# A change to a kernel

A Trainium2 kernel in Tile. Each change is traced through the code before it is run; then its result is given, and at the end why.

## The inputs

From the reference program:

~~~python
kernel_name = 'mk_conv_preact_d2_conv_nchw768_32eb48'
~~~

The reference program's inputs, by name, type and shape:

~~~text
x: float32 [2, 768, 64, 64]
L0_conv_in_proj_w: float32 [1536, 768]
L0_conv_conv_w: float32 [1536, 1, 3, 3]
L0_conv_conv_b: float32 [1536]
L0_conv_x_proj_w: float32 [56, 1536]
L0_conv_dt_w: float32 [1, 1536, 48]
L0_conv_dt_b: float32 [1, 1536]
L0_conv_A_log: float32 [1, 1536, 4]
L0_conv_D_param: float32 [1, 1536]
L0_conv_ln_g: float32 [1536]
L0_conv_ln_b: float32 [1536]
L0_conv_out_proj_w: float32 [768, 1536]
L1_conv_W_qkv: float32 [768, 768]
L1_conv_W_out: float32 [768, 768]
L1_conv_temp: float32 [12, 1]
~~~

## The kernel

This version passes the check below.

~~~python
from contextlib import ExitStack
import concourse.bass as bass
import concourse.tile as tile
from concourse import mybir
from concourse._compat import with_exitstack
F32 = mybir.dt.float32
AF = mybir.ActivationFunctionType
ALU = mybir.AluOpType
AX = mybir.AxisListType
PSUM = bass.MemoryType.PSUM
DRAM = bass.MemoryType.DRAM
P = 128
NB, DM, H, W = 2, 768, 64, 64
L = H * W
DI = 2 * DM
R = DM // 16
NS = 4
RX = R + 2 * NS
KM = DM // P
KI = DI // P
G = 32
GC = DM // G
HEADS = 12
HD = DM // HEADS
EPS = 1e-5
TR = 8
TL = TR * W
NT = H // TR
NI = NB * NT
NQ0 = NI * KI
QL = 512
NQ = L // QL
NBLK = L // P
PC_W, PC_A, PC_D, PC_CB, PC_DB, PC_G, PC_B, PC_N = 0, 9, 13, 14, 15, 16, 17, 18
EXPLN_SET = "natural_log_exp_and_others"
SILU_SET = "silu_and_others"
SOFTPLUS_SET = "softplus"
PE_TAPS = ((1, 7), (1, 3, 7))
DVE_TAPS = ((0, 2, 3, 5, 6, 8), (0, 2, 5, 6, 8))
AHEAD = 15
BEHIND = 12
XD2 = 64
XM = XD2 + R
def group_norm_stats(nc, pool, ps_tile, mv, gavg, gsel, mean, rstd):
    def group_average(src, dst):
        pg = ps_tile("pg")
        for k in range(KM):
            nc.tensor.matmul(pg[:G, 0:1], gavg[:, k, :], src[:, k : k + 1], start=(k == 0), stop=(k == KM - 1))
        gs = pool.tile([G, 1], F32, tag="gn_g", name="gs")
        nc.vector.tensor_copy(gs, pg[:G, 0:1])
        pb = ps_tile("pb")
        for k in range(KM):
            nc.tensor.matmul(pb[:, k : k + 1], gsel[:, k, :], gs, start=True, stop=True)
        nc.vector.tensor_copy(dst, pb[:, :KM])
    cm = pool.tile([P, KM], F32, tag="gn_cm", name="cm")
    nc.vector.tensor_copy(cm, mv[:, :, 0])
    group_average(cm, mean)
    d = pool.tile([P, KM], F32, tag="gn_d", name="d")
    nc.vector.tensor_sub(d, cm, mean)
    nc.vector.tensor_mul(d, d, d)
    nc.vector.tensor_add(d, d, mv[:, :, 1])
    var = pool.tile([P, KM], F32, tag="gn_var", name="var")
    group_average(d, var)
    nc.vector.tensor_scalar_add(var, var, EPS)
    sd = pool.tile([P, KM], F32, tag="gn_sd", name="sd")
    nc.scalar.activation(sd, var, AF.Sqrt)
    nc.vector.reciprocal(rstd, sd)
@with_exitstack
def layer0(ctx, tc, nc, consts, x, in_wP, xp_wP, dt_wP, out_wT, pc_in, comb_in, pick_in, xsum_in, gavg_in, gsel_in, wo_dr, bc_dr, x1, stats1):
    ident, ones, eps_c = consts
    wp = ctx.enter_context(tc.tile_pool(name="l0w", bufs=1))
    pc = wp.tile([P, KI, PC_N], F32, name="pc")
    nc.sync.dma_start(pc, pc_in)
    comb = wp.tile([P, 2, P], F32, name="comb")
    nc.sync.dma_start(comb, comb_in)
    xsum = wp.tile([P, XM], F32, name="xsum")
    nc.sync.dma_start(xsum, xsum_in)
    pick = wp.tile([2, P + 1], F32, name="pick")
    nc.sync.dma_start(pick, pick_in)
    xp_w = wp.tile([P, KI, XD2], F32, name="xp_w")
    dt_w = wp.tile([XM, KI // 2, P], F32, name="dt_w")
    neg_a = wp.tile([P, KI, NS], F32, name="neg_a")
    bias_o = wp.tile([P, KM], F32, name="bias_o")
    xscale = [wp.tile([P, KM], F32, name=f"xscale{b}") for b in range(NB)]
    xbias = [wp.tile([P, KM], F32, name=f"xbias{b}") for b in range(NB)]
    xv = [x[b].rearrange("(k p) h w -> p k (h w)", p=P) for b in range(NB)]
    gp = ctx.enter_context(tc.tile_pool(name="l0gn", bufs=1))
    st_in = [gp.tile([P, KM, L // 512, 6], F32, name="st_in")] * NB
    mv_in = [gp.tile([P, KM, 2], F32, name=f"mv_in{b}") for b in range(NB)]
    xs_bufs = [wp.tile([P, TR + 2, W + 2], F32, name=f"xs{j}") for j in range(2)]
    carry = [wp.tile([P, 2, W], F32, name=f"carry{c}") for c in range(KI)]
    state = [wp.tile([P, NS], F32, name=f"state{c}") for c in range(KI)]
    zst = wp.tile([P, NS], F32, name="zst")
    nc.gpsimd.memset(zst, 0.0)
    for xs in xs_bufs:
        nc.gpsimd.memset(xs, 0.0)
    for c in range(KI):
        nc.gpsimd.memset(carry[c][:, 0, :], 0.0)
    xd = wp.tile([XM, TL], F32, name="xd")
    rs = wp.tile([P, TL], F32, name="rs")
    xin = ctx.enter_context(tc.tile_pool(name="l0x", bufs=9))
    slots = ctx.enter_context(tc.tile_pool(name="l0u", bufs=AHEAD + BEHIND + 9))
    wst = ctx.enter_context(tc.tile_pool(name="l0s", bufs=5))
    wk = ctx.enter_context(tc.tile_pool(name="l0wk", bufs=2))
    psA = ctx.enter_context(tc.tile_pool(name="l0_psa", bufs=1, space=PSUM))
    psC = ctx.enter_context(tc.tile_pool(name="l0_psc", bufs=1, space=PSUM))
    psZ = ctx.enter_context(tc.tile_pool(name="l0_psz", bufs=1, space=PSUM))
    psX = ctx.enter_context(tc.tile_pool(name="l0_psx", bufs=1, space=PSUM))
    psO = ctx.enter_context(tc.tile_pool(name="l0_pso", bufs=1, space=PSUM))
    psS = ctx.enter_context(tc.tile_pool(name="l0_pss", bufs=1, space=PSUM))
    acc = psC.tile([P, 512], F32, tag="acc", name="acc_mark")
    nc.tensor.matmul(acc, ident, xs_bufs[0][:, :TR, :W], start=True, stop=True)
    pieces = {}
    def gn_load(b, v):
        k, h = divmod(v, L // 512)
        if b == 0:
            pieces[b, v] = slots.tile([P, 512], F32, tag="u", name=f"xg{b}_{v}")
        else:
            tag, bufs = (("delta", 3), ("sq", 3), ("o", 2))[v % 8 // 3]
            pieces[b, v] = wk.tile([P, 512], F32, tag=tag, name=f"xg{b}_{v}", bufs=bufs)
        nc.sync.dma_start(pieces[b, v], xv[b][:, k, h * 512 : (h + 1) * 512])
    def gn_piece(b, v):
        k, h = divmod(v, L // 512)
        nc.vector.bn_stats(st_in[b][:, k, h, :], pieces.pop((b, v)))
    def gn_finish(b):
        for k in range(KM):
            nc.vector.bn_aggr(mv_in[b][:, k, :], st_in[b][:, k, :, :])
        gavg = wst.tile([P, KM, G], F32, tag="w", name=f"gavg{b}")
        nc.sync.dma_start(gavg, gavg_in)
        gsel = wst.tile([G, KM, P], F32, tag="w", name=f"gsel{b}")
        nc.sync.dma_start(gsel, gsel_in)
        mean = gp.tile([P, KM], F32, name=f"xmean{b}")
        group_norm_stats(
            nc, gp, lambda name: psZ.tile([P, 512], F32, tag="pz", name=f"{name}{b}"), mv_in[b], gavg, gsel, mean, xscale[b]
        )
        nc.vector.tensor_scalar_mul(stats1[b][:, :, 2 * NT], mv_in[b][:, :, 0], -1.0)
        nc.vector.tensor_mul(xbias[b], mean, xscale[b])
        nc.vector.tensor_scalar_mul(xbias[b], xbias[b], -1.0)
    HM = DM // 2
    def out_weights_load(sp):
        wg = sp.tile([P, KI, DM], F32, name="wg")
        for k in range(0, KI, 3):
            nc.sync.dma_start(wg[:, k : k + 3, :], out_wT[k * P : (k + 3) * P, :].rearrange("(k p) m -> p k m", p=P))
        return wg
    def out_weights(sp, wg):
        gb = psO.tile([P, 2, 512], F32, tag="po", name="pgb")
        for e in range(2):
            for k in range(KI):
                nc.tensor.matmul(
                    gb[:2, e, :HM], pc[:, k, PC_G : PC_B + 1], wg[:, k, e * HM : (e + 1) * HM], start=(k == 0), stop=(k == KI - 1)
                )
        rows = sp.tile([2, 2, HM], F32, name="gb_rows")
        nc.scalar.copy(rows, gb[:2, :, :HM])
        rv = rows.rearrange("r e m -> r (e m)")
        pb = psS.tile([P, 512], F32, tag="st", name="pbo")
        for m in range(KM):
            nc.tensor.matmul(pb[:, m : m + 1], rv[:, m * P : (m + 1) * P], pick[:, P : P + 1], start=True, stop=True)
        nc.scalar.copy(bias_o, pb[:, :KM])
        wm = psO.tile([P, 2, 512], F32, tag="po", name="pwm")
        for e in range(2):
            nc.tensor.matmul(wm[:, e, :HM], pick[:, :P], rows[:, e, :], start=True, stop=True)
        wmean = sp.tile([P, 2, HM], F32, name="wmean")
        nc.scalar.copy(wmean, wm[:, :, :HM])
        for k in range(KI):
            nc.gpsimd.tensor_scalar_mul(wg[:, k, :], wg[:, k, :], pc[:, k, PC_G : PC_G + 1])
            nc.gpsimd.tensor_sub(wg[:, k, :], wg[:, k, :], wmean.rearrange("p e m -> p (e m)"))
    def out_weights_store(wg, k):
        nc.sync.dma_start(
            wo_dr[:, k // 3, :, k % 3, :].rearrange("q p m -> p q m"), wg[:, k, :].rearrange("p (q m) -> p q m", m=2 * P)
        )
    us, deltas, dus, sqs = {}, {}, {}, {}
    xts, x0s, wis, wos, pas, accs, dgs, pxs, pzs, sts, pos, xrs, os_ = {}, {}, {}, {}, {}, {}, {}, {}, {}, {}, {}, {}, {}
    def where(n):
        i, c = divmod(n, KI)
        return i, c, i // NT, i % NT
    def load_x(i, k):
        b, t = divmod(i, NT)
        xt = xin.tile([P, TL], F32, tag="xt", name=f"xt{i}_{k}")
        n = min(TL, L - W - t * TL)
        nc.sync.dma_start(xt[:, :n], xv[b][:, k, W + t * TL : W + t * TL + n])
        if n < TL and b + 1 < NB:
            nc.sync.dma_start(xt[:, n:], xv[b + 1][:, k, : TL - n])
        xts[i, k] = xt
    def norm_x(i, k):
        b, t = divmod(i, NT)
        n = min(TL, L - W - t * TL)
        for bb, c in ((b, slice(0, n)), (b + 1, slice(n, TL))):
            if bb < NB and c.start < TL:
                nc.scalar.activation(
                    xts[i, k][:, c], xts[i, k][:, c], AF.Identity, bias=xbias[bb][:, k : k + 1], scale=xscale[bb][:, k : k + 1]
                )
    def load_wi(n):
        w = wst.tile([P, KM, P], F32, tag="w", name=f"wi{n}")
        nc.sync.dma_start(w, in_wP[n % KI])
        wis[n] = w
    def load_wo(g):
        r = g % KI
        w = wst.tile([P, 3, 2 * P], F32, tag="w", name=f"wo{g}")
        nc.sync.dma_start(w, wo_dr[r // 4, r % 4])
        wos[g] = w
    def row0(n):
        if n == 0:
            x0s[0] = wk.tile([P, KM, W], F32, tag="xr", name="x0", bufs=4)
            nc.sync.dma_start(x0s[0], xv[0][:, :, :W])
            for k in range(KM):
                nc.scalar.activation(
                    x0s[0][:, k, :], x0s[0][:, k, :], AF.Identity, bias=xbias[0][:, k : k + 1], scale=xscale[0][:, k : k + 1]
                )
        p0 = psZ.tile([P, 512], F32, tag="pz", name=f"pa0_{n}")
        for k in range(KM):
            nc.tensor.matmul(p0[:, :W], wis[n][:, k, :], x0s[0][:, k, :], start=(k == 0), stop=(k == KM - 1))
        nc.scalar.copy(carry[n][:, 1, :], p0[:, :W])
    def in_proj(n):
        i, c, b, t = where(n)
        nn = TL if t < NT - 1 or b + 1 < NB else TL - W
        w = wis.pop(n)
        pa = psA.tile([P, 512], F32, tag="psa", name=f"pa{n}")
        for k in range(KM):
            nc.tensor.matmul(pa[:, :nn], w[:, k, :], xts[i, k][:, :nn], start=(k == 0), stop=(k == KM - 1))
        pas[n] = pa
    def in_proj_evict(n):
        i, c, b, t = where(n)
        pa = pas.pop(n)
        xs = xs_bufs[n % 2]
        nr = TR if t < NT - 1 else TR - 1
        nc.scalar.copy(xs[:, 0:2, 1 : W + 1], carry[c])
        nc.scalar.copy(xs[:, 2 : 2 + nr, 1 : W + 1], pa[:, : nr * W].rearrange("p (h w) -> p h w", w=W))
        if t < NT - 1:
            nc.scalar.copy(carry[c], pa[:, (TR - 2) * W :].rearrange("p (h w) -> p h w", w=W))
        else:
            nc.vector.memset(xs[:, TR + 1, :], 0.0)
            if b + 1 < NB:
                nc.vector.memset(carry[c][:, 0, :], 0.0)
                nc.scalar.copy(carry[c][:, 1, :], pa[:, (TR - 1) * W :])
    def diag(a):
        c = a % KI
        taps = PE_TAPS[a % 2]
        dg = wk.tile([P, 3, P], F32, tag="dg", name=f"dg{a}")
        for q, j in enumerate(taps):
            nc.scalar.activation(dg[:, q, :], ident, AF.Copy, scale=pc[:, c, PC_W + j : PC_W + j + 1])
        dgs[a] = dg
    def tap_act(a):
        acc = psC.tile([P, 512], F32, tag="acc", name=f"acc{a}")
        nc.scalar.activation(
            acc.rearrange("p (h w) -> p h w", w=W), xs_bufs[a % 2][:, 1 : 1 + TR, 1 : 1 + W], AF.Copy,
            scale=pc[:, a % KI, PC_W + 4 : PC_W + 5],
        )
        accs[a] = acc
    def taps_pe(a):
        xs, dg = xs_bufs[a % 2], dgs.pop(a)
        taps = PE_TAPS[a % 2]
        for q, j in enumerate(taps):
            dy, dx = divmod(j, 3)
            nc.tensor.matmul(
                accs[a], dg[:, q, :], xs[:, dy : dy + TR, dx : dx + W], start=False, stop=(q == len(taps) - 1),
                skip_group_check=True,
            )
    def taps_dve(a):
        c = a % KI
        taps = DVE_TAPS[a % 2]
        xs, acc = xs_bufs[a % 2], accs.pop(a).rearrange("p (h w) -> p h w", w=W)
        u = slots.tile([P, TL], F32, tag="u", name=f"u{a}")
        us[a] = u
        for j in taps:
            dy, dx = divmod(j, 3)
            dst = u.rearrange("p (h w) -> p h w", w=W) if j == taps[-1] else acc
            nc.vector.scalar_tensor_tensor(
                dst, xs[:, dy : dy + TR, dx : dx + W], pc[:, c, PC_W + j : PC_W + j + 1], acc, ALU.mult, ALU.add
            )
    def silu(a):
        nc.scalar.activation(us[a], us[a], AF.Silu, bias=pc[:, a % KI, PC_CB : PC_CB + 1])
    def x_proj_pair(a):
        i, c, b, t = where(a)
        if c == 0:
            pxs[i] = psX.tile([P, 512], F32, tag="px", name=f"px{i}")
        for e in range(2):
            nc.tensor.matmul(
                pxs[i][e * XD2 : (e + 1) * XD2, :], xp_w[:, c + e, :], us[a + e], start=(c == 0), stop=(c == KI - 2)
            )
    def x_dbl(i):
        xe = wk.tile([P, TL], F32, tag="o", name=f"xe{i}")
        nc.scalar.copy(xe, pxs.pop(i))
        px = psX.tile([P, 512], F32, tag="px", name=f"pxs{i}")
        nc.tensor.matmul(px[:XM, :], xsum, xe, start=True, stop=True)
        nc.scalar.copy(xd, px[:XM, :])
        nc.sync.dma_start(bc_dr[i], xd[R : R + 2 * NS, :])
    def load_bc(i, h):
        nc.sync.dma_start(bc[:, h * NS : (h + 1) * NS, :], bc_dr[i][h * NS : (h + 1) * NS, :].partition_broadcast(P))
    def dt_pair(g):
        pz = psZ.tile([P, 2, 512], F32, tag="pz", name=f"pz{g}")
        for e in range(2):
            r = slice(e * XD2, e * XD2 + R)
            nc.tensor.matmul(pz[:, e, :], dt_w[r, (g % KI) // 2, :], xd[r, :], start=True, stop=True)
        pzs[g] = pz
    def softplus_pair(g):
        pz = pzs.pop(g)
        for e in range(2):
            deltas[g + e] = wk.tile([P, TL], F32, tag="delta", name=f"dl{g + e}", bufs=3)
            nc.scalar.activation(deltas[g + e], pz[:, e, :], AF.Softplus, bias=pc[:, (g + e) % KI, PC_DB : PC_DB + 1])
    def exps(g):
        c = g % KI
        for n in range(NS):
            nc.scalar.activation(das[g % 2][:, n, 1:], deltas[g], AF.Exp, scale=neg_a[:, c, n : n + 1])
    def du(g):
        dus[g] = wk.tile([P, TL], F32, tag="du", name=f"du{g}")
        nc.gpsimd.tensor_mul(dus[g], deltas.pop(g), us[g])
    def sum1(g):
        da = das[g % 2]
        nc.gpsimd.tensor_add(da[:, 0:2, 1:], da[:, 0:2, 1:], da[:, 2:4, 1:])
    def sum2(g):
        da = das[g % 2]
        nc.gpsimd.tensor_add(da[:, 0, 1:], da[:, 0, 1:], da[:, 1, 1:])
    def scan(g):
        i, c, b, t = where(g)
        nc.vector.tensor_mul(s[:, :, 1:], dus.pop(g).unsqueeze(1).to_broadcast([P, NS, TL]), bc[:, :NS, :])
        sf = s.rearrange("p n l -> p (n l)")
        nc.vector.tensor_tensor_scan(sf, das[g % 2].rearrange("p n l -> p (n l)"), sf, 0.0, ALU.mult, ALU.add)
    def state_in(g):
        i, c, b, t = where(g)
        nc.scalar.copy(s[:, :, 0], state[c] if t else zst)
    def times_c(g):
        nc.vector.tensor_mul(das[g % 2][:, :, 1:], s[:, :, 1:], bc[:, NS:, :])
    def state_out(g):
        i, c, b, t = where(g)
        if t < NT - 1:
            nc.scalar.copy(state[c], s[:, :, TL])
    def tail(g):
        nc.vector.scalar_tensor_tensor(
            us[g], us[g], pc[:, g % KI, PC_D : PC_D + 1], das[g % 2][:, 0, 1:], ALU.mult, ALU.add
        )
    def square(g):
        sqs[g] = wk.tile([P, TL], F32, tag="sq", name=f"sq{g}", bufs=3)
        nc.scalar.activation(sqs[g], us[g], AF.Square)
    def sums_pair(g):
        i, c, b, t = where(g)
        if c == 0:
            sts[i] = psS.tile([P, 512], F32, tag="st", name=f"st{i}")
        st = sts[i]
        for j in range(4):
            e = j % 2
            src = us[g + e] if j < 2 else sqs.pop(g + e)
            nc.tensor.matmul(st[32 * j : 32 * (j + 1), :], ones[:, :32], src, start=(c == 0), stop=(c == KI - 2))
    def norm_sums(i):
        pt = wk.tile([P, TL], F32, tag="sq", name=f"pt{i}", bufs=3)
        nc.scalar.copy(pt, sts.pop(i))
        sqs["pt"] = pt
    def norm_rs(i):
        pt = sqs.pop("pt")
        pm = psZ.tile([P, 2, 512], F32, tag="pz", name=f"pm{i}")
        for e in range(2):
            nc.tensor.matmul(pm[:, e, :], comb[:, e, :], pt, start=True, stop=True)
        mu2 = wk.tile([P, TL], F32, tag="sq", name=f"mu2_{i}", bufs=3)
        nc.scalar.activation(mu2, pm[:, 0, :], AF.Square)
        return pm, mu2
    def norm_rs2(i, pm, mu2):
        nc.vector.scalar_tensor_tensor(mu2, mu2, -1.0, pm[:, 1, :], ALU.mult, ALU.add)
        nc.vector.tensor_scalar_max(mu2, mu2, 0.0)
        nc.scalar.activation(rs, mu2, AF.Ln, bias=eps_c)
        nc.scalar.activation(rs, rs, AF.Exp, scale=-0.5)
    def load_xr(g):
        i, r = (g - BEHIND) // KI, g % KI
        b, t = divmod(i, NT)
        for e in range(2):
            m = 2 * (r // 4) + e
            xr = wk.tile([P, TL], F32, tag="xr", name=f"xr{i}_{m}", bufs=4)
            nc.sync.dma_start(xr, xv[b][:, m, t * TL : (t + 1) * TL])
            xrs[i, m] = xr
    def out_proj(g):
        i, r = (g - BEHIND) // KI, g % KI
        w = wos.pop(g)
        if r % 4 == 0:
            pos[0] = psO.tile([P, 2, 512], F32, tag="po", name=f"po{g}")
        po = pos[0]
        for kk in range(3):
            k = 3 * (r % 4) + kk
            for e in range(2):
                nc.tensor.matmul(
                    po[:, e, :], w[:, kk, e * P : (e + 1) * P], us[i * KI + k], start=(k == 0), stop=(k == KI - 1)
                )
            if r // 4 == 2:
                del us[i * KI + k]
    def out_evict(g):
        po = pos[0]
        for e in range(2):
            o = wk.tile([P, TL], F32, tag="o", name=f"o{g}_{e}")
            nc.vector.tensor_mul(o, po[:, e, :], rs)
            os_[e] = o
    def out_store(g):
        i, r = (g - 1 - BEHIND) // KI, (g - 1) % KI
        b, t = divmod(i, NT)
        for e in range(2):
            m = 2 * (r // 4) + e
            xr = xrs[i, m]
            nc.vector.scalar_tensor_tensor(xr, os_[e], bias_o[:, m : m + 1], xr, ALU.add, ALU.add)
            nc.sync.dma_start(x1[b][m * P : (m + 1) * P, t * TL : (t + 1) * TL], xr)
    def out_sums(g):
        i, r = (g - 3 - BEHIND) // KI, (g - 3) % KI
        b, t = divmod(i, NT)
        for e in range(2):
            m = 2 * (r // 4) + e
            xr = xrs.pop((i, m))
            for q, f in enumerate((AF.Identity, AF.Square)):
                nc.scalar.activation(
                    os_[e], xr, f, bias=stats1[b][:, m, 2 * NT : 2 * NT + 1], accum_out=stats1[b][:, m, q * NT + t : q * NT + t + 1]
                )
    N_PIECE = KM * (L // 512)
    PER_STEP = 3
    with tc.manual_schedule():
        for v in range(N_PIECE):
            gn_load(0, v)
            gn_piece(0, v)
        for k in range(KM):
            load_x(0, k)
        load_wi(0)
        nc.sync.dma_start(xp_w, xp_wP)
        nc.sync.dma_start(dt_w, dt_wP)
        gn_finish(0)
        for k in range(KM):
            norm_x(0, k)
        nc.scalar.activation(neg_a, pc[:, :, PC_A : PC_A + NS], AF.Exp)
        nc.scalar.mul(neg_a, neg_a, -1.0)
        def step(g, prep=None):
            a, n = g + AHEAD, g + AHEAD + 2
            v = n
            do_b, do_c = 0 <= g < NQ0, BEHIND <= g < NQ0 + BEHIND
            if n + 1 < NQ0:
                load_wi(n + 1)
            if BEHIND <= g + 1 < NQ0 + BEHIND:
                load_wo(g + 1)
            if do_c and g % 4 == 1:
                load_xr(g)
            if n < KI:
                row0(n)
            for q in range(v * PER_STEP, min((v + 1) * PER_STEP, N_PIECE)):
                gn_load(1, q)
            if g % 2 == 1 and 0 <= g + 1 < NQ0:
                dt_pair(g + 1)
            if n < NQ0:
                in_proj(n)
            if g % 2 == 1 and 0 <= g - 3 < NQ0:
                sums_pair(g - 3)
            if BEHIND < g <= NQ0 + BEHIND and (g - BEHIND) % 4 == 0:
                out_evict(g)
            if 0 <= a < NQ0:
                taps_dve(a)
            for q in range((v - 1) * PER_STEP, min(v * PER_STEP, N_PIECE)):
                if q >= 0:
                    gn_piece(1, q)
            if BEHIND + 2 < g and (g - BEHIND) % 4 == 2:
                out_sums(g)
            if 0 <= a + 1 < NQ0:
                diag(a + 1)
            do_silu = g % 4 == 1 and 0 < a <= NQ0
            do_soft = g % 2 == 1 and 0 <= g + 1 < NQ0
            if do_silu:
                nc.scalar.preload_act_table_set(SILU_SET)
                for q in range(4):
                    silu(a - 4 + q)
            if do_soft:
                nc.scalar.preload_act_table_set(SOFTPLUS_SET)
                softplus_pair(g + 1)
            if do_soft or do_silu:
                nc.scalar.preload_act_table_set(EXPLN_SET)
            if 0 <= a + 1 < NQ0:
                tap_act(a + 1)
            if n < NQ0:
                in_proj_evict(n)
                i, c, b, t = where(n)
                if i + 1 < NI:
                    for k in {6: [0], 7: [1], 8: [2], 11: [3, 4, 5]}.get(c, []):
                        load_x(i + 1, k)
                    for k in {8: [0], 9: [1], 10: [2], 11: [3, 4, 5]}.get(c, []):
                        norm_x(i + 1, k)
            if g % KI == 1 and BEHIND < g < NQ0 + BEHIND:
                norm_sums(g // KI - 1)
            rs_now = g % KI == 2 and BEHIND < g < NQ0 + BEHIND
            if rs_now:
                pm, mu2 = norm_rs(g // KI - 1)
            if 0 <= g - 1 < NQ0:
                sum1(g - 1)
            if do_b:
                du(g)
            if 0 <= g - 1 < NQ0:
                sum2(g - 1)
            if do_b:
                scan(g)
                if g % KI == KI - 1 and g + 1 < NQ0:
                    load_bc(g // KI + 1, 0)
            if rs_now:
                norm_rs2(g // KI - 1, pm, mu2)
            if 0 <= g - 1 < NQ0:
                tail(g - 1)
            if g == -1:
                load_bc(0, 0)
                load_bc(0, 1)
            if 0 <= g - 1 < NQ0:
                square(g - 1)
            if 0 <= g + 1 < NQ0:
                exps(g + 1)
            if do_b:
                state_out(g)
            if do_b:
                times_c(g)
                if g % KI == KI - 1 and g + 1 < NQ0:
                    load_bc(g // KI + 1, 1)
            if 0 <= g + 1 < NQ0:
                state_in(g + 1)
            if do_c:
                out_proj(g)
            if 0 <= a + 1 < NQ0:
                taps_pe(a + 1)
            if prep:
                prep()
            if do_silu:
                for q in range(0, 4, 2):
                    x_proj_pair(a - 4 + q)
            if g % KI == KI - 2 and 0 <= g // KI + 1 < NI:
                x_dbl(g // KI + 1)
            if BEHIND < g <= NQ0 + BEHIND and (g - BEHIND) % 4 == 0:
                out_store(g)
            if (v - 1) * PER_STEP == N_PIECE:
                gn_finish(1)
        with tc.tile_pool(name="l0st", bufs=1) as sp:
            wg = out_weights_load(sp)
            for g in range(-AHEAD - 2, -1):
                step(g, (lambda: out_weights(sp, wg)) if g == -AHEAD + 5 else None)
                if g >= -AHEAD + 7:
                    for k in ((g + AHEAD - 7) * 2, (g + AHEAD - 7) * 2 + 1):
                        if k < KI:
                            out_weights_store(wg, k)
        late = ctx.enter_context(tc.tile_pool(name="l0l", bufs=1))
        bc = late.tile([P, 2 * NS, TL], F32, name="bc")
        das = [late.tile([P, NS, TL + 1], F32, name=f"da{j}") for j in range(2)]
        for da in das:
            nc.gpsimd.memset(da[:, :, 0], 0.0)
        s = late.tile([P, NS, TL + 1], F32, name="s")
        for g in range(-1, NQ0 + BEHIND + 3):
            step(g)
@with_exitstack
def layer1(ctx, tc, nc, consts, x1, stats1, qkvT, woutT, temp_c, gavg_in, gsel_in, hcol_in, hsel_in, esel_in, out):
    ident, ones, eps_c = consts
    wp = ctx.enter_context(tc.tile_pool(name="l1w", bufs=1))
    slots = ctx.enter_context(tc.tile_pool(name="l1s", bufs=KM * NQ + 4))
    xin = ctx.enter_context(tc.tile_pool(name="l1x", bufs=2))
    wk = ctx.enter_context(tc.tile_pool(name="l1wk", bufs=2))
    psO = ctx.enter_context(tc.tile_pool(name="l1_pso", bufs=2, space=PSUM))
    psQ = ctx.enter_context(tc.tile_pool(name="l1_psq", bufs=2, space=PSUM))
    psT = ctx.enter_context(tc.tile_pool(name="l1_pst", bufs=2, space=PSUM))
    psB = ctx.enter_context(tc.tile_pool(name="l1_psb", bufs=2, space=PSUM))
    w_qkv = wp.tile([P, KM, DM], F32, name="w_qkv")
    nc.scalar.dma_start(w_qkv, qkvT.rearrange("(k p) m -> p k m", p=P))
    temp = wp.tile([P, KM], F32, name="temp")
    nc.scalar.dma_start(temp, temp_c)
    hcol = wp.tile([P, KM, 32], F32, name="hcol")
    nc.scalar.dma_start(hcol, hcol_in)
    hsel = wp.tile([P, HEADS], F32, name="hsel")
    nc.scalar.dma_start(hsel, hsel_in)
    esel = wp.tile([HEADS, KM, P], F32, name="esel")
    nc.scalar.dma_start(esel, esel_in)
    gavg = wp.tile([P, KM, G], F32, name="gavg")
    nc.scalar.dma_start(gavg, gavg_in)
    gsel = wp.tile([G, KM, P], F32, name="gsel")
    nc.scalar.dma_start(gsel, gsel_in)
    def pass1_setup(b):
        mv = wk.tile([P, KM, 2], F32, tag="mv", name=f"mv1_{b}")
        for q in range(2):
            nc.vector.tensor_reduce(mv[:, :, q], stats1[b][:, :, q * NT : (q + 1) * NT], AX.X, ALU.add)
        nc.vector.tensor_scalar_mul(mv, mv, 1.0 / L)
        sq = wk.tile([P, KM], F32, tag="msq", name=f"msq{b}")
        nc.vector.tensor_mul(sq, mv[:, :, 0], mv[:, :, 0])
        nc.vector.tensor_sub(mv[:, :, 1], mv[:, :, 1], sq)
        nc.vector.tensor_scalar_max(mv[:, :, 1], mv[:, :, 1], 0.0)
        nc.vector.tensor_sub(mv[:, :, 0], mv[:, :, 0], stats1[b][:, :, 2 * NT])
        mean = wk.tile([P, KM], F32, tag="mean", name=f"mean1_{b}")
        rstd = wk.tile([P, KM], F32, tag="rstd", name=f"rstd1_{b}")
        group_norm_stats(nc, wk, lambda name: psO.tile([P, 512], F32, tag="pso", name=name), mv, gavg, gsel, mean, rstd)
        ss = wk.tile([P, KM, NQ], F32, tag="ss", name=f"ss{b}")
        return dict(mean=mean, rstd=rstd, ss=ss, w=[[None] * NQ for _ in range(KM)])
    def load_x(b, j):
        xt = xin.tile([P, KM, QL], F32, tag="xt", name=f"x1t{b}_{j}")
        nc.sync.dma_start(xt, x1[b].rearrange("(k p) l -> p k l", p=P)[:, :, j * QL : (j + 1) * QL])
        return xt
    def pass1(b, s, j):
        xt = load_x(b, j)
        for k in range(KM):
            nc.vector.tensor_scalar(
                xt[:, k, :], xt[:, k, :], s["mean"][:, k : k + 1], s["rstd"][:, k : k + 1], ALU.subtract, ALU.mult
            )
        for m in range(KM):
            pq = psQ.tile([P, QL], F32, tag="psq", name=f"pq{b}_{j}_{m}")
            for k in range(KM):
                nc.tensor.matmul(pq, w_qkv[:, k, m * P : (m + 1) * P], xt[:, k, :], start=(k == 0), stop=(k == KM - 1))
            w = slots.tile([P, QL], F32, tag="w", name=f"w{b}_{j}_{m}")
            nc.vector.tensor_copy(w, pq)
            junk = wk.tile([P, QL], F32, tag="sq", name=f"jk{b}_{j}_{m}", bufs=3)
            nc.scalar.activation(junk, w, AF.Square, accum_out=s["ss"][:, m, j : j + 1])
            s["w"][m][j] = w
    def softmax(b, s):
        nrm = wk.tile([P, KM], F32, tag="nrm", name=f"nrm{b}")
        nc.vector.tensor_reduce(nrm, s["ss"], AX.X, ALU.add)
        nc.scalar.activation(nrm, nrm, AF.Sqrt)
        nc.vector.tensor_scalar_max(nrm, nrm, 1e-12)
        nc.vector.reciprocal(nrm, nrm)
        nc.vector.tensor_mul(nrm, nrm, nrm)
        nc.vector.tensor_mul(nrm, nrm, temp)
        gcol = wk.tile([P, KM, 32], F32, tag="gcol", name=f"gcol{b}")
        for m in range(KM):
            nc.vector.tensor_scalar_mul(gcol[:, m, :], hcol[:, m, :], nrm[:, m : m + 1])
        pi = wk.tile([P, NBLK, HEADS], F32, tag="pi", name=f"pi{b}", bufs=1)
        nb = QL // P
        for j in range(NQ):
            pl = psT.tile([P, 512], F32, tag="pst", name=f"pl{b}_{j}")
            plv = pl[:, : nb * HEADS].rearrange("p (q h) -> p q h", h=HEADS)
            pr = psQ.tile([P, QL], F32, tag="psq", name=f"pr{b}_{j}")
            for m in range(KM):
                w2 = wk.tile([P, QL], F32, tag="sq", name=f"w2{b}_{j}_{m}", bufs=3)
                w = s["w"][m][j]
                if m % 2:
                    nc.vector.tensor_mul(w2, w, w)
                else:
                    nc.scalar.activation(w2, w, AF.Square)
                r = 32 * (m % 4)
                nc.tensor.matmul(pr[r : r + 32, :], gcol[:, m, :], w2, start=(m < 4), stop=(m in (2, 3, 4, 5)))
            lt = wk.tile([P, QL], F32, tag="jk2", name=f"lt{b}_{j}")
            nc.scalar.copy(lt, pr)
            for q in range(nb):
                nc.tensor.matmul(plv[:, q, :], lt[:, q * P : (q + 1) * P], hsel, start=True, stop=True)
            nc.vector.tensor_copy(pi[:, j * nb : (j + 1) * nb, :], plv)
        mx = wk.tile([P, NBLK], F32, tag="mx", name=f"mx{b}")
        bshape = [P, NBLK, HEADS]
        nc.vector.tensor_reduce(mx, pi, AX.X, ALU.max)
        nc.vector.tensor_sub(pi, pi, mx.unsqueeze(2).to_broadcast(bshape))
        nc.scalar.activation(pi, pi, AF.Exp)
        sm = wk.tile([P, NBLK], F32, tag="sm", name=f"sm{b}")
        nc.vector.tensor_reduce(sm, pi, AX.X, ALU.add)
        nc.vector.reciprocal(sm, sm)
        nc.vector.tensor_mul(pi, pi, sm.unsqueeze(2).to_broadcast(bshape))
        ph = wk.tile([P, HEADS], F32, tag="ph", name=f"ph{b}")
        nc.vector.tensor_reduce(ph, pi.rearrange("p q h -> p h q"), AX.X, ALU.add)
        pp = psT.tile([P, 512], F32, tag="pst", name=f"pp{b}")
        nc.tensor.matmul(pp[:, :HEADS], ones, ph, start=True, stop=True)
        ppv = pp[:, :HEADS].rearrange("p (m e) -> p m e", e=2)
        rp = wk.tile([P, KM], F32, tag="rp", name=f"rp{b}")
        for e in range(2):
            h = slice(e * HD, (e + 1) * HD)
            nc.vector.tensor_scalar_add(rp[h, :], ppv[h, :, e], 1e-8)
        nc.vector.reciprocal(rp, rp)
        s["pi"], s["rp"] = pi, rp
        s["dots"] = wk.tile([P, KM, NQ], F32, tag="dots", name=f"dots{b}")
    def pass2(b, s, j):
        nb = QL // P
        pt = psT.tile([P, 512], F32, tag="pst", name=f"pt{b}_{j}")
        for q in range(nb):
            nc.tensor.matmul(pt[:HEADS, q * P : (q + 1) * P], s["pi"][:, j * nb + q, :], ident, start=True, stop=True)
        pit = wk.tile([HEADS, QL], F32, tag="pit", name=f"pit{b}_{j}")
        nc.scalar.copy(pit, pt[:HEADS, :])
        for m in range(KM):
            pb = psB.tile([P, QL], F32, tag="psb", name=f"ppb{b}_{j}_{m}")
            nc.tensor.matmul(pb, esel[:, m, :], pit, start=True, stop=True)
            w = s["w"][m][j]
            v = slots.tile([P, QL], F32, tag="w", name=f"v{b}_{j}_{m}")
            nc.vector.tensor_mul(v, pb, w)
            junk = wk.tile([P, QL], F32, tag="jk2", name=f"jk2{b}_{j}_{m}")
            nc.vector.tensor_tensor_reduce(
                junk, v, w, 1.0, 0.0, ALU.mult, ALU.add, s["dots"][:, m, j : j + 1]
            )
            s["w"][m][j] = v
    def attn(b, s):
        wo = wp.tile([P, KM, DM], F32, tag="w_out", name=f"w_out{b}")
        nc.scalar.dma_start(wo, woutT.rearrange("(k p) m -> p k m", p=P))
        at = wk.tile([P, KM], F32, tag="at", name=f"at{b}")
        nc.vector.tensor_reduce(at, s["dots"], AX.X, ALU.add)
        nc.vector.tensor_mul(at, at, s["rp"])
        nc.vector.tensor_scalar_add(at, at, 1.0)
        nc.vector.reciprocal(at, at)
        nc.vector.tensor_scalar_mul(at, at, -1.0)
        for k in range(KM):
            nc.vector.tensor_scalar_mul(wo[:, k, :], wo[:, k, :], at[:, k : k + 1])
        s["wo"] = wo
    def pass3(b, s, j):
        for m in range(KM):
            xr = wk.tile([P, QL], F32, tag="xr", name=f"xr1_{b}_{j}_{m}", bufs=3)
            nc.sync.dma_start(xr, x1[b][m * P : (m + 1) * P, j * QL : (j + 1) * QL])
            po = psO.tile([P, QL], F32, tag="pso", name=f"po1_{b}_{j}_{m}")
            for k in range(KM):
                nc.tensor.matmul(po, s["wo"][:, k, m * P : (m + 1) * P], s["w"][k][j], start=(k == 0), stop=(k == KM - 1))
            nc.vector.tensor_add(xr, po, xr)
            nc.sync.dma_start(out[b][m * P : (m + 1) * P, j * QL : (j + 1) * QL], xr)
        for m in range(KM):
            s["w"][m][j] = None
    prev = None
    for b in range(NB):
        s = pass1_setup(b)
        for j in range(NQ):
            if prev is not None:
                pass3(b - 1, prev, j)
            pass1(b, s, j)
        softmax(b, s)
        for j in range(NQ):
            pass2(b, s, j)
        attn(b, s)
        prev = s
    for j in range(NQ):
        pass3(NB - 1, prev, j)
@with_exitstack
def mamba_then_attention(
    ctx, tc, x, in_wP, xp_wP, dt_wP, out_wT, pc_in, comb_in, pick_in, xsum_in, qkvT, woutT, temp_c, ident_in, gavg_in, gsel_in, hcol_in, hsel_in, esel_in, out
):
    nc = tc.nc
    keep = ctx.enter_context(tc.tile_pool(name="keep", bufs=1))
    dram = ctx.enter_context(tc.tile_pool(name="dram", bufs=1, space=DRAM))
    x1 = [dram.tile([DM, L], F32, name=f"x1_{b}") for b in range(NB)]
    stats1 = [keep.tile([P, KM, 2 * NT + 1], F32, name=f"stats1_{b}") for b in range(NB)]
    ident = keep.tile([P, P], F32, name="ident")
    nc.sync.dma_start(ident, ident_in)
    ones = keep.tile([P, P], F32, name="ones")
    nc.vector.memset(ones, 1.0)
    eps_c = keep.tile([P, 1], F32, name="eps_c")
    nc.vector.memset(eps_c, EPS)
    consts = (ident, ones, eps_c)
    wo_dr = dram.tile([KM // 2, KI // 3, P, 3, 2 * P], F32, name="wo_dr")
    bc_dr = [dram.tile([2 * NS, TL], F32, name=f"bc_dr{i}") for i in range(NI)]
    layer0(tc, nc, consts, x, in_wP, xp_wP, dt_wP, out_wT, pc_in, comb_in, pick_in, xsum_in, gavg_in, gsel_in, wo_dr, bc_dr, x1, stats1)
    layer1(tc, nc, consts, x1, stats1, qkvT, woutT, temp_c, gavg_in, gsel_in, hcol_in, hsel_in, esel_in, [out[b].rearrange("c h w -> c (h w)") for b in range(NB)])
def kernel(**inputs):
    import numpy as np
    import concourse.bacc as bacc
    from concourse.bass_utils import run_bass_kernel_spmd
    a = {k: np.asarray(v) for k, v in inputs.items()}
    def rows(v, n):
        return v.reshape(KI, P, n).transpose(1, 0, 2)
    p0 = "L0_conv_"
    pc = np.concatenate(
        [
            rows(a[p0 + "conv_w"], 9),
            rows(a[p0 + "A_log"], NS),
            rows(a[p0 + "D_param"], 1),
            rows(a[p0 + "conv_b"], 1),
            rows(a[p0 + "dt_b"], 1),
            rows(a[p0 + "ln_g"], 1),
            rows(a[p0 + "ln_b"], 1),
        ],
        axis=2,
    )
    temp_c = np.repeat(a["L1_conv_temp"].reshape(KM, 2), HD, axis=1).T
    ch = np.arange(DM)
    gavg = np.zeros((DM, G), np.float32)
    gavg[ch, ch // GC] = 1.0 / GC
    gsel = np.zeros((G, DM), np.float32)
    gsel[ch // GC, ch] = 1.0
    comb = np.zeros((P, 2, P), np.float32)
    comb[[0, 32], 0, :] = 1.0 / DI
    comb[[64, 96], 1, :] = 1.0 / DI
    pick = np.zeros((2, P + 1), np.float32)
    pick[0, :P] = 1.0 / DI
    pick[1, P] = 1.0
    hcol = np.zeros((P, KM, 32), np.float32)
    for m in range(KM):
        hcol[np.arange(P), m, 2 * m + np.arange(P) // HD] = 1.0
    hd = np.arange(HEADS)
    hsel = np.zeros((P, HEADS), np.float32)
    hsel[32 * (hd // 2 % 4) + hd, hd] = 1.0
    esel = np.zeros((HEADS, DM), np.float32)
    esel[ch // HD, ch] = 1.0
    in_wP = a[p0 + "in_proj_w"].T.reshape(KM, P, KI, P).transpose(2, 1, 0, 3)
    xpT = a[p0 + "x_proj_w"].T.reshape(KI, P, RX)
    xp_wP = np.zeros((P, KI, XD2), np.float32)
    xp_wP[:, :, :RX] = xpT.transpose(1, 0, 2)
    xsum = np.zeros((P, XM), np.float32)
    for e in range(2):
        xsum[e * XD2 + np.arange(RX), np.arange(RX)] = 1.0
        xsum[e * XD2 + np.arange(R), XD2 + np.arange(R)] = 1.0
    dtT = a[p0 + "dt_w"][0].T.reshape(R, KI // 2, 2, P)
    dt_wP = np.zeros((XM, KI // 2, P), np.float32)
    dt_wP[:R] = dtT[:, :, 0]
    dt_wP[XD2:] = dtT[:, :, 1]
    arrays = {
        "x": a["x"],
        "in_wP": in_wP,
        "xp_wP": xp_wP,
        "dt_wP": dt_wP,
        "out_wT": a[p0 + "out_proj_w"].T,
        "pc_in": pc,
        "comb_in": comb,
        "pick_in": pick,
        "xsum_in": xsum,
        "qkvT": a["L1_conv_W_qkv"].T,
        "woutT": a["L1_conv_W_out"].T,
        "temp_c": temp_c,
        "ident_in": np.eye(P, dtype=np.float32),
        "gavg_in": gavg.reshape(KM, P, G).transpose(1, 0, 2),
        "gsel_in": gsel.reshape(G, KM, P),
        "hcol_in": hcol,
        "hsel_in": hsel,
        "esel_in": esel.reshape(HEADS, KM, P),
    }
    arrays = {k: np.ascontiguousarray(v) for k, v in arrays.items()}
    nc = bacc.Bacc("TRN2", target_bir_lowering=False, num_devices=1)
    args = {
        k: nc.dram_tensor(k, v.shape, mybir.dt.from_np(v.dtype), kind="ExternalInput").ap() for k, v in arrays.items()
    }
    out = nc.dram_tensor("out", (NB, DM, H, W), F32, kind="ExternalOutput").ap()
    with tile.TileContext(nc) as tc:
        mamba_then_attention(tc, out=out, **args)
    r = run_bass_kernel_spmd(nc, [arrays], core_ids=[0])
    return r.results[0]["out"]
~~~

## The check

Each version is built for the chip and then run in the instruction-level simulator with its race detector on. The run must end, and the outputs must be finite and agree with the reference within bounds. A version can fail by a data race, a semaphore race, a deadlock, NaN or inf, wrong values, a read of memory that it has not written, or a refusal by the build. The simulator fills memory that was never written with NaN and refuses most reads of bytes that still belong to an earlier tile. Tile gives a tile its slot at its first write; tiles of one tag take their slots in the order in which the code first writes them, while other ready work may be reordered; a deadlock over slots is found when the kernel is built.

## Change 1, to the kernel above

~~~diff
--- before.py
+++ after.py
@@ -90,8 +90,8 @@
     xs_bufs = [wp.tile([P, TR + 2, W + 2], F32, name=f"xs{j}") for j in range(2)]
     carry = [wp.tile([P, 2, W], F32, name=f"carry{c}") for c in range(KI)]
     state = [wp.tile([P, NS], F32, name=f"state{c}") for c in range(KI)]
-    zst = wp.tile([P, NS], F32, name="zst")
-    nc.gpsimd.memset(zst, 0.0)
+    zeros = wp.tile([P, W + 2], F32, name="zeros")
+    nc.gpsimd.memset(zeros, 0.0)
     for xs in xs_bufs:
         nc.gpsimd.memset(xs, 0.0)
     for c in range(KI):
@@ -116,7 +116,7 @@
         if b == 0:
             pieces[b, v] = slots.tile([P, 512], F32, tag="u", name=f"xg{b}_{v}")
         else:
-            tag, bufs = (("delta", 3), ("sq", 3), ("o", 2))[v % 8 // 3]
+            tag, bufs = (("delta", 3), ("sq", 3), ("du", 2))[v % 8 // 3]
             pieces[b, v] = wk.tile([P, 512], F32, tag=tag, name=f"xg{b}_{v}", bufs=bufs)
         nc.sync.dma_start(pieces[b, v], xv[b][:, k, h * 512 : (h + 1) * 512])
     def gn_piece(b, v):
@@ -169,7 +169,7 @@
             wo_dr[:, k // 3, :, k % 3, :].rearrange("q p m -> p q m"), wg[:, k, :].rearrange("p (q m) -> p q m", m=2 * P)
         )
     us, deltas, dus, sqs = {}, {}, {}, {}
-    xts, x0s, wis, wos, pas, accs, dgs, pxs, pzs, sts, pos, xrs, os_ = {}, {}, {}, {}, {}, {}, {}, {}, {}, {}, {}, {}, {}
+    xts, x0s, wis, wos, pas, accs, dgs, pxs, pzs, sts, pos, xrs = {}, {}, {}, {}, {}, {}, {}, {}, {}, {}, {}, {}
     def where(n):
         i, c = divmod(n, KI)
         return i, c, i // NT, i % NT
@@ -228,9 +228,9 @@
         if t < NT - 1:
             nc.scalar.copy(carry[c], pa[:, (TR - 2) * W :].rearrange("p (h w) -> p h w", w=W))
         else:
-            nc.vector.memset(xs[:, TR + 1, :], 0.0)
+            nc.scalar.copy(xs[:, TR + 1, :], zeros)
             if b + 1 < NB:
-                nc.vector.memset(carry[c][:, 0, :], 0.0)
+                nc.scalar.copy(carry[c][:, 0, :], zeros[:, :W])
                 nc.scalar.copy(carry[c][:, 1, :], pa[:, (TR - 1) * W :])
     def diag(a):
         c = a % KI
@@ -277,12 +277,16 @@
             nc.tensor.matmul(
                 pxs[i][e * XD2 : (e + 1) * XD2, :], xp_w[:, c + e, :], us[a + e], start=(c == 0), stop=(c == KI - 2)
             )
-    def x_dbl(i):
+    def x_halves(i):
         xe = wk.tile([P, TL], F32, tag="o", name=f"xe{i}")
         nc.scalar.copy(xe, pxs.pop(i))
+        pxs["halves"] = xe
+    def x_sum(i):
         px = psX.tile([P, 512], F32, tag="px", name=f"pxs{i}")
-        nc.tensor.matmul(px[:XM, :], xsum, xe, start=True, stop=True)
-        nc.scalar.copy(xd, px[:XM, :])
+        nc.tensor.matmul(px[:XM, :], xsum, pxs.pop("halves"), start=True, stop=True)
+        pxs["sum"] = px
+    def x_dbl(i):
+        nc.scalar.copy(xd, pxs.pop("sum")[:XM, :])
         nc.sync.dma_start(bc_dr[i], xd[R : R + 2 * NS, :])
     def load_bc(i, h):
         nc.sync.dma_start(bc[:, h * NS : (h + 1) * NS, :], bc_dr[i][h * NS : (h + 1) * NS, :].partition_broadcast(P))
@@ -317,7 +321,7 @@
         nc.vector.tensor_tensor_scan(sf, das[g % 2].rearrange("p n l -> p (n l)"), sf, 0.0, ALU.mult, ALU.add)
     def state_in(g):
         i, c, b, t = where(g)
-        nc.scalar.copy(s[:, :, 0], state[c] if t else zst)
+        nc.scalar.copy(s[:, :, 0], state[c] if t else zeros[:, :NS])
     def times_c(g):
         nc.vector.tensor_mul(das[g % 2][:, :, 1:], s[:, :, 1:], bc[:, NS:, :])
     def state_out(g):
@@ -381,17 +385,13 @@
                 del us[i * KI + k]
     def out_evict(g):
         po = pos[0]
-        for e in range(2):
-            o = wk.tile([P, TL], F32, tag="o", name=f"o{g}_{e}")
-            nc.vector.tensor_mul(o, po[:, e, :], rs)
-            os_[e] = o
-    def out_store(g):
         i, r = (g - 1 - BEHIND) // KI, (g - 1) % KI
         b, t = divmod(i, NT)
         for e in range(2):
             m = 2 * (r // 4) + e
             xr = xrs[i, m]
-            nc.vector.scalar_tensor_tensor(xr, os_[e], bias_o[:, m : m + 1], xr, ALU.add, ALU.add)
+            nc.vector.tensor_mul(po[:, e, :], po[:, e, :], rs)
+            nc.vector.scalar_tensor_tensor(xr, po[:, e, :], bias_o[:, m : m + 1], xr, ALU.add, ALU.add)
             nc.sync.dma_start(x1[b][m * P : (m + 1) * P, t * TL : (t + 1) * TL], xr)
     def out_sums(g):
         i, r = (g - 3 - BEHIND) // KI, (g - 3) % KI
@@ -399,9 +399,10 @@
         for e in range(2):
             m = 2 * (r // 4) + e
             xr = xrs.pop((i, m))
+            junk = wk.tile([P, TL], F32, tag="o", name=f"jk{g}_{e}")
             for q, f in enumerate((AF.Identity, AF.Square)):
                 nc.scalar.activation(
-                    os_[e], xr, f, bias=stats1[b][:, m, 2 * NT : 2 * NT + 1], accum_out=stats1[b][:, m, q * NT + t : q * NT + t + 1]
+                    junk, xr, f, bias=stats1[b][:, m, 2 * NT : 2 * NT + 1], accum_out=stats1[b][:, m, q * NT + t : q * NT + t + 1]
                 )
     N_PIECE = KM * (L // 512)
     PER_STEP = 3
@@ -433,12 +434,17 @@
                 row0(n)
             for q in range(v * PER_STEP, min((v + 1) * PER_STEP, N_PIECE)):
                 gn_load(1, q)
+            xd_now = g % KI == KI - 2 and 0 <= g // KI + 1 < NI
+            if xd_now:
+                x_halves(g // KI + 1)
             if g % 2 == 1 and 0 <= g + 1 < NQ0:
                 dt_pair(g + 1)
             if n < NQ0:
                 in_proj(n)
             if g % 2 == 1 and 0 <= g - 3 < NQ0:
                 sums_pair(g - 3)
+            if xd_now:
+                x_sum(g // KI + 1)
             if BEHIND < g <= NQ0 + BEHIND and (g - BEHIND) % 4 == 0:
                 out_evict(g)
             if 0 <= a < NQ0:
@@ -463,6 +469,8 @@
                 nc.scalar.preload_act_table_set(EXPLN_SET)
             if 0 <= a + 1 < NQ0:
                 tap_act(a + 1)
+            if xd_now:
+                x_dbl(g // KI + 1)
             if n < NQ0:
                 in_proj_evict(n)
                 i, c, b, t = where(n)
@@ -514,10 +522,6 @@
             if do_silu:
                 for q in range(0, 4, 2):
                     x_proj_pair(a - 4 + q)
-            if g % KI == KI - 2 and 0 <= g // KI + 1 < NI:
-                x_dbl(g // KI + 1)
-            if BEHIND < g <= NQ0 + BEHIND and (g - BEHIND) % 4 == 0:
-                out_store(g)
             if (v - 1) * PER_STEP == N_PIECE:
                 gn_finish(1)
         with tc.tile_pool(name="l0st", bufs=1) as sp:
~~~

### Trace

1. The hunks in order:
- `zst` [P,4] becomes `zeros` [P,66] in pool `l0w`, memset by GpSimd.
- `gn_load` for b=1: the third tag changes from `o` to `du`, 2 bufs.
- The dict `os_` is dropped.
- `in_proj_evict`: two VectorE memsets become ScalarE copies from `zeros`, into row 9 of `xs` and row 0 of `carry[c]`.
- `x_dbl` is split into `x_halves` (tag `o`), `x_sum` (PSUM tag `px`) and `x_dbl` (`xd`, `bc_dr`).
- `state_in` reads `zeros[:, :NS]`.
- `out_evict` multiplies in place in PSUM `po`, then adds into `xr` and stores to `x1`. `out_store` is gone.
- `out_sums` takes its own `junk` tile, tag `o`.
- `step`: the three pieces are placed earlier, and the old calls are removed.

2. `zeros` space. 264 bytes pad to 288, where `zst` took 32, so growth is 256. The total in bytes per partition:
- `keep`: 832+512+512+32 = 1888.
- `l0w` before the change: 25344 (pc 864, comb 1024, xsum 448, pick 544, xp_w 3072, dt_w 3072, neg_a 192, bias_o 32, scales 128, xs 5312, carry 6144, state 384, zst 32, xd and rs 4096).
- `l0gn`: 1504. `l0x`: 18432. `l0u`: 36×2048 = 73728. `l0s`: 15360.
- `l0wk`: 14×2048+3072 = 31744.
- Sum: 168000. With `l0st` (36864+3072+3072 = 43008) it is 211008; with the `late` pool (16384+3×8224 = 41056) it is 209056.
- The peak becomes 211264. The Trainium skill's SBUF page gives about 208 KiB usable, so about 1500 bytes remain. It fits.

3. `zeros` shapes and writers. `xs[:, TR + 1, :]` is [P,66] against `zeros` [P,66]; `carry[c][:, 0, :]` is [P,64] against `zeros[:, :W]`; `s[:, :, 0]` is [P,4] against `zeros[:, :NS]`. All 66 columns are written by `nc.gpsimd.memset(zeros, 0.0)` before any reader, and Tile adds the cross-engine wait. Is row 9 of `xs` overwritten afterwards? At t=7, `nr` is 7, so the pa copy fills rows 2 to 8 only. Is the carry cleared before it is used? `nc.scalar.copy(xs[:, 0:2, 1 : W + 1], carry[c])` comes earlier on the same engine. The buffer written is `n % 2` with n=a+2, the parity of a; `taps_dve(a)` reads it earlier in the step, while `tap_act(a+1)` and `taps_pe(a+1)` use the other buffer. Tile tracks that WAR. Closed.

4. The `du` tag. Could a piece wait for a slot that is freed only later? N_PIECE is 48, three per step. Step v loads 3v..3v+2, then reads 3v-3..3v-1.
- v=2: pieces 6 and 7 take the two `du` slots, and 8 takes a `delta` slot whose piece 0 was read at v=1.
- v=4: piece 14 needs piece 6's slot, read at v=3.
- v=5: piece 15 needs piece 7's, also read at v=3.
- v=15 (g=-2): pieces 45, 46, 47; 46 and 47 are `du` and replace 38 and 39, read at v=13 and v=14.
- Piece 47 is read at v=16, g=-1. The first `du(g)` is at g=0, later in program order.

Both uses are 2048 bytes with 2 bufs (the `wk` default is 2). Closed; it also takes `xe0` off the path of those pieces.

5. Is `pxs[i]` complete at the new `x_halves`? `xd_now` holds at g=-2, 10, 22, ..., 178, with i=0, 1, 2, ..., 15; at g=190 the index is 16 and it is off, and at g=-14 it is -1 and off. `x_proj_pair` runs at g%4==1 for a-4..a-1. At g=-3, a=12 covers channels 8 to 11 of i=0. At g=9, a=24 covers 20 to 23 of i=1. So the last matmuls, with `stop`, fall one step earlier. All 128 partitions are written, since e gives 0:64 and 64:128. Complete.

6. Slot `px`, one buffer. `x_sum` first writes a new tile after `nc.scalar.copy(xe, pxs.pop(i))`, which is the last access of the old one. The tile `px` is read by `x_dbl` in the same step. The next `pxs` tile starts at g=-1+... (g%12==1, a-4 divisible by 12), such as g=1 or 13, after it. PE reaches `x_sum` having waited only on ScalarE work placed earlier, so no cycle forms. The keys `"halves"` and `"sum"` do not collide with integer keys.

7. Is `xd` overwritten before its last reader? `dt_pair` for pair (10, 11) is issued at g=9. The pair (12, 13) is issued at g=11 and must see the new `xd`. The copy in step 10 lies between them; `dt_pair` is off in step 10 because g is even. `load_bc(1, 0)` at g=11 reads `bc_dr[1]` after the store of step 10, a tracked DRAM tile. For i=0, g=-2 precedes `dt_pair(0)` and `load_bc(0, ...)` at g=-1. ScalarE copy needs no particular table: the Trainium skill's page on activation LUTs says cheap functions such as copy are in every set. Closed.

8. Tag `o`, two slots. At g=22 both `x_halves` and `out_sums` run. First writes: `xe2`, `jk22_0`, `jk22_1`. The third needs either slot of the tag to come free: that of `jk22_0`, accessed only by its own two activations just before on ScalarE, or that of `xe2`, whose only reader is the `x_sum` matmul, issued before `out_sums` and dependent on nothing later: it follows `in_proj(39)` and, g being even, no `sums_pair`. ScalarE waits, then proceeds. At g=18 the two junks replace finished tiles. No deadlock.

9. `out_evict` at its new place. At g=16 `pos[0]` is the tile of `out_proj` 12..15, k 0..11, with `stop` at k=11. The new `po` is made later in step 16. i=(15-12)//12=0, r=3, m=0,1; `load_xr(13)` gave `xrs[0, 0]` and `xrs[0, 1]`. A middle trip, g=24: i=0, r=11, m=4,5, loaded at g=21. The last, g=204: r=11, i=(203-12)//12=15, loaded at g=201. `rs` for i=0 is made at g=14 and next at g=26, so evictions 16, 20 and 24 see the right one. `bias_o` is filled at g=-10.

10. Are the PSUM operands legal? `nc.vector.tensor_mul(po[:, e, :], po[:, e, :], rs)` has one PSUM tensor input and one in SBUF, and writes fp32. The next op reads `po` from PSUM and `xr` from SBUF, with a pointer scalar in SBUF. The PSUM page allows at most one PSUM tensor input and 4-byte writes. The in-place regions coincide exactly. The multiply and its reader are both on VectorE; a same-engine read-after-write needs a wait, which Tile's RAW tracking emits. Does the DVE write disturb accumulation? Written bits ignore VectorE, and the next group in this bank opens with `start=(k == 0)`. A bank conflict with PE would need `out_proj(16)` unordered, but it takes the single `po` slot only on release after both VectorE ops.

11. `out_sums` at g=18 reads `xr` after its VectorE write of step 16; `junk` is written twice on ScalarE and never read. The `xr` slots: two loaded at 17 beside two held until 18, four in all; g=21 reuses those released by the store and by `out_sums(18)`. The last call is g=206, inside the loop's end. No reference to `os_` or `out_store` remains.

12. Weighing: arithmetic is unchanged, (po·rs)+bias+xr in the same order, and no count, slot or writer disagrees. The riskiest new access is the in-place multiply in PSUM `po`, closed by the single PSUM operand in fp32 and by the slot release before the next `out_proj` tile. Next is the junk/`xe` sharing at g=22, closed by `x_sum` standing before `out_sums`. The forecast is a pass.

Verdict before the run: it passes the check (chance of passing: 93 in 100).

### Result

The version passed the check. It also gave the right result on a Trainium2 chip.

## Why change 1 passed

A near version deadlocked:

~~~text
DeadlockException: Deadlock detected!
Tile xe0_1171 (needed by I-1172, InstTensorCopy from kernel.py::282) is waiting for a slot of tag 'o' of pool 'l0wk' (bufs=2); all of that tag's slots are held by xg1_46_1167, xg1_47_1169.
If the tiles on a line above must be live at the same time, raise bufs= for their tag or give some of them another tag.
  line 807, in kernel: with tile.TileContext(nc) as tc:
~~~

From that version to this one:

~~~diff
--- before.py
+++ after.py
@@ -117,5 +117,5 @@
             pieces[b, v] = slots.tile([P, 512], F32, tag="u", name=f"xg{b}_{v}")
         else:
-            tag, bufs = (("delta", 3), ("sq", 3), ("o", 2))[v % 8 // 3]
+            tag, bufs = (("delta", 3), ("sq", 3), ("du", 2))[v % 8 // 3]
             pieces[b, v] = wk.tile([P, 512], F32, tag=tag, name=f"xg{b}_{v}", bufs=bufs)
         nc.sync.dma_start(pieces[b, v], xv[b][:, k, h * 512 : (h + 1) * 512])
@@ -807,4 +807,4 @@
     with tile.TileContext(nc) as tc:
         mamba_then_attention(tc, out=out, **args)
-    return None
+    r = run_bass_kernel_spmd(nc, [arrays], core_ids=[0])
     return r.results[0]["out"]
~~~

The easiest place to break is step g=-2 (v=15). There `gn_load(1, q)` writes pieces 45 to 47, and `x_halves(0)` now follows at once, ahead of `tap_act(14)` on ScalarE. `gn_piece` reads pieces 46 and 47 only at g=-1, behind `taps_dve(14)` on VectorE.

The near version kept `("o", 2)`, so pieces 46 and 47 (46%8=6, 47%8=7) held both `o` slots. The message names exactly `xg1_46` and `xg1_47` as holders and `xe0` as the waiter. The rest of the cycle is read from the code, so likely: `xe0` waits for `gn_piece`, which stands behind `taps_dve(14)`. That needs `tap_act(14)`, which stands behind the `xe0` copy.

With `("du", 2)` the pieces leave `o`, and the first `du(g)` comes at g=0, after both reads.

In the kernel before the change the same tag was shared safely: `x_dbl` stood at the end of `step`, after `tap_act(a + 1)` and `taps_pe(a + 1)`, so VectorE could reach the pieces' reads.

The deciding rule is the message's: a tile waits for a slot of its tag, here with bufs=2. The near version's build failed, so no program reached a chip.

The trace in hindsight. Step 4 decided it by moving the pieces to `du`, yet it said only that this "takes `xe0` off the path of those pieces". It never traced the cycle through `tap_act(14)` and `taps_dve(14)`. Step 8 examined `o` at g=18 and g=22, not at g=-2, and step 12 ranked the PSUM multiply riskiest.

Step 6 is false: "having waited only on ScalarE work placed earlier". PE also waits for DMA, since `in_proj` reads the tile that `load_wi` fills, and for VectorE, since `out_proj` reads `us` after `tail`.

The pass settles the space sum, the in-place PSUM multiply and the `xe`/junk sharing; the chip result was right too.

To carry over. When a tile's first write is moved earlier in a step under a fixed schedule, list who holds its tag's slots at that point, and check that their last readers do not stand behind work queued after the moved instruction.
